# A change to a kernel

A Trainium2 kernel in raw Bass. Each change is traced through the code before it is run; then its result is given, and at the end why.

## The inputs

From the reference program:

~~~python
kernel_name = 'mk_seq_postln_d1_jaxref_r4_b829c3'
~~~

The reference program's inputs, by name, type and shape:

~~~text
L0_attn_x: float32 [8, 512, 256]
L0_attn_norm1_w: float32 [256]
L0_attn_norm1_b: float32 [256]
L0_attn_gate_w: float32 [256, 512]
L0_attn_gate_b: float32 [512]
L0_attn_state_w: float32 [256, 256]
L0_attn_state_b: float32 [256]
L0_attn_out_w: float32 [256, 256]
L0_attn_out_b: float32 [256]
L0_attn_norm2_w: float32 [256]
L0_attn_norm2_b: float32 [256]
L0_attn_mlp_w1: float32 [256, 1024]
L0_attn_mlp_b1: float32 [1024]
L0_attn_mlp_w2: float32 [1024, 256]
L0_attn_mlp_b2: float32 [256]
L0_ffn_ln_gamma: float32 [256]
L0_ffn_ln_beta: float32 [256]
L0_ffn_abel_w: float32 [256, 256]
L0_ffn_abel_b: float32 [256]
L0_ffn_moe_gate_w: float32 [256, 8]
L0_ffn_moe_gate_b: float32 [8]
L0_ffn_ew1: float32 [8, 256, 512]
L0_ffn_eb1: float32 [8, 512]
L0_ffn_ew2: float32 [8, 512, 256]
L0_ffn_eb2: float32 [8, 256]
L0_ffn_gens: float32 [3, 256, 256]
L0_ffn_gc_w: float32 [512, 1]
L0_ffn_gc_b: float32 [1]
~~~

## The kernel

This version passes the check below. Parts that the changes do not touch are left out, as marked.

~~~python
import concourse.bass as bass
from concourse import mybir
from contextlib import ExitStack
F32 = mybir.dt.float32
BF16 = mybir.dt.bfloat16
I32 = mybir.dt.int32
U32 = mybir.dt.uint32
ALU = mybir.AluOpType
ACT = mybir.ActivationFunctionType
AX = mybir.AxisListType
P = 128
BATCHES, TOKENS, D = 8, 512, 256
KC = D // P
TT = TOKENS // P
# ... lines 15 to 18 left out
FC = FE // P
# ... lines 20 to 23 left out
REGION = NTILES * P
HOME, FIRST = 2 * D, 2 * D + 2
# ... lines 26 to 32 stand in the diff
def split_product(nc, dst, lhs, rhs, terms, start=True, stop=True):
    n, last = 0, None
    total = 3 * terms
    for k in range(terms):
        for a, b in ((0, 0), (0, 1), (1, 0)):
            last = nc.tensor.matmul(dst, lhs(a, k), rhs(b, k), start=start and n == 0,
# ... lines 39 to 41 left out
GENS = 3
SQ_MAX = 20
R177 = 177.0 ** 0.5
C3 = 2.0 / 3.0
C1, C2 = C3 * (1 + R177) / 88, C3 * (1 + R177) / 352
C4 = (-271 + 29 * R177) / (315 * C3)
C5, C6 = 11 * (-1 + R177) / (1260 * C3), 11 * (-9 + R177) / (5040 * C3)
C7 = (89 - R177) / (5040 * C3 * C3)
CY2 = (857 - 58 * R177) / 630
def phase_a(nc, t, kept, scratch, added):
    (ident, gamma, beta, wdense, wtop, gate_part, tef, tile_expert, tile_row, nowhere, turnmat) = [kept[n] for n in (
        "ident", "gamma", "beta", "wdense", "wtop", "gate_part", "tef", "tile_expert", "tile_row", "nowhere", "turnmat")]
    ab_dram, abx_dram, zs_dram = scratch["abel"], scratch["abx"], scratch["zs"]
    ctx = ExitStack()
    with ctx:
        def sb(name, shape, dt=F32):
            return ctx.enter_context(nc.sbuf_tensor(name, shape, dt))
# ... lines 59 to 61 left out
        def sem(name):
            used.append(ctx.enter_context(nc.semaphore(name)))
            return used[-1]
        neg_half = sb("neg_half", [P, 2 * TT])
        eps_t = sb("eps_t", [P, TT])
        n1w, n1b = sb("n1w", [P, KC]), sb("n1b", [P, KC])
# ... lines 68 to 72 left out
        state_b_row = sb("state_b_row", [P, D])
        vectors = [(n1w, "n1w"), (n1b, "n1b"), (n2w, "n2w"), (n2b, "n2b"), (gate_b, "gate_b"),
# ... lines 75 to 82 left out
        weights = [(gate_w, "gate_w", KC, 2 * D), (state_w, "state_w", KC, D), (out_w, "out_w", KC, D),
# ... lines 84 to 87 left out
        mean_b = sb("mean_b", [P, 1])
# ... lines 89 to 101 left out
        x_in = sb("x_in", [P, 2, TT, D])
        x_ob = sb("x_ob", [P, TT, D])
        x_res = sb("x_res", [P, 2, TT, D])
        st1, mv1, rs1 = sb("st1", [P, TT, 6]), sb("mv1", [P, TT, 2]), sb("rs1", [P, TT])
# ... lines 106 to 108 left out
        z1 = sb("z1", [P, TT, D])
        xn = sb("xn", [P, KC, TOKENS])
        xn_s = sb("xn_s", [P, 2, KC, TOKENS], BF16)
# ... lines 112 to 127 left out
        MAT = GENS * KC * D
# ... lines 129 to 134 left out
        A, A2, U, L, X, aT = [shared[:, n * MAT:(n + 1) * MAT].rearrange("p (g k d) -> p g k d", g=GENS, k=KC)
                              for n in range(6)]
# ... lines 137 to 143 stand in the diff
        abx = staged[:, 0, TT * D:2 * TT * D].rearrange("p (t d) -> p t d", t=TT)
        z4T_s = staged[:, 1, TT * D:2 * TT * D].bitcast(BF16).rearrange("p (k n) -> p k n", k=2 * KC)
# ... lines 146 to 164 left out
        bank = [pb(f"bank{k}", [P, 512]) for k in range(8)]
        def token_pair(k):
            return bank[k][:, :].rearrange("p (t d) -> p t d", t=2)
        vec_in, w_head, w_tail = sem("vec_in"), sem("w_head"), sem("w_tail")
        w_in = [sem("w_in_even"), sem("w_in_odd")]
        mean_done, ident_done = sem("mean_done"), sem("ident_done")
        x_loaded = sem("x_loaded")
        st1_r, mv1_r, ve1_r, rs1_r, z1_r = [sem(n) for n in ("st1_r", "mv1_r", "ve1_r", "rs1_r", "z1_r")]
        st2_r, mv2_r, ve2_r, rs2_r, z2_r = [sem(n) for n in ("st2_r", "mv2_r", "ve2_r", "rs2_r", "z2_r")]
        st3_r, mv3_r, ve3_r, rs3_r, z4_r = [sem(n) for n in ("st3_r", "mv3_r", "ve3_r", "rs3_r", "z4_r")]
        zT_done, xn_r, xn_head, xn_tail = [sem(n) for n in ("zT_done", "xn_r", "xn_head", "xn_tail")]
        gate_done, g_r, xg_r, g_head, g_tail, gg_head, gg_tail = [sem(n) for n in (
            "gate_done", "g_r", "xg_r", "g_head", "g_tail", "gg_head", "gg_tail")]
        zz_done, az_r, rz_r, ez_r, lz_r, delta_r, decay_r = [sem(n) for n in (
            "zz_done", "az_r", "rz_r", "ez_r", "lz_r", "delta_r", "decay_r")]
# ... lines 180 to 194 left out
        lg_r, picked_r, rank_done, pos_r, first_r, home_r, seen_r, route_r = [sem(n) for n in (
            "lg_r", "picked_r", "rank_done", "pos_r", "first_r", "home_r", "seen_r", "route_r")]
# ... lines 197 to 202 stand in the diff
        LAST = BATCHES - 1
        LAG = 2
        def mat(k):
            return bank[k][:, :].rearrange("p (c d) -> p c d", c=KC)
        block = ctx.enter_context(nc.Block())
        @block.sync
        def _(sp):
            def load_x(i, par):
                wait(sp, z1_r, TT * (i - 1))
                sp.dma_start(x_in[:, par], t["x"][i].rearrange("(t p) d -> p t d", p=P)).then_inc(x_loaded, 16)
            def lay_biases(i, par):
                wait(sp, x1_r, 2 * i)
                sp.dma_start(x_ob[:, :, :], row4("out_b_row")).then_inc(ob_set, 16)
                wait(sp, v_r, 2 * (i - 1))
                sp.dma_start(x_res[:, par], row4("mlp_b2_row")).then_inc(b2_set, 16)
# ... lines 218 to 230 left out
                sp.dma_start(abx_dram[j].rearrange("(t p) d -> p t d", p=P), abx).then_inc(abx_stored, 16)
            sp.dma_start(A, t["gens"].rearrange("g (k p) n -> p g k n", p=P)).then_inc(gens_in, 16)
# ... lines 233 to 254 stand in the diff
                if i >= LAG:
                    turn_rows(i - LAG)
# ... lines 257 to 264 left out
        def _(pool):
            nc.gpsimd.memset(ident[:, :], 0.0).then_inc(ident_done, 1)
            nc.gpsimd.memset(neg_half[:, :], -0.5)
            nc.gpsimd.memset(eps_t[:, :], EPS).then_inc(ident_done, 1)
            pool.wait_ge(ident_done, 2)
            nc.gpsimd.affine_select(out=ident[:, :], in_=ident[:, :], compare_op=ALU.not_equal, fill=1.0,
                                    base=0, pattern=[[-1, P]], channel_multiplier=1).then_inc(ident_done, 1)
# ... lines 272 to 277 stand in the diff
            nc.gpsimd.memset(rows[:, :, :, HOME:ROW], 0.0)
            nc.gpsimd.memset(ones[:, :], 1.0).then_inc(const_r, 1)
# ... lines 280 to 283 left out
            for e in range(NE):
                nc.gpsimd.memset(ebase[:, e:e + 1], float(e * REGION // P)).then_inc(const_r, 1)
# ... lines 286 to 290 left out
            pool.wait_ge(fill_r, 1)
            nc.gpsimd.memset(fill[:, :, HOME:HOME + 2].bitcast(I32), NOWHERE).then_inc(fill_r, 1)
# ... lines 293 to 303 stand in the diff
                                        ve3[:, :, :].rearrange("p a t -> p (a t)"), neg_half[:, :], ALU.pow)\
                    .then_inc(rs3_r, 1)
            def add_x(i, par):
                src = t["x"][i].rearrange("(t p) d -> p t d", p=P)
                pool.wait_ge(ob_set, 16 * i + 16)
                nc.gpsimd.dma_start(x_ob[:, :, :], src, accum_op=ALU.add).then_inc(xob_r, 16)
                pool.wait_ge(b2_set, 16 * i + 16)
                nc.gpsimd.dma_start(x_res[:, par], src, accum_op=ALU.add).then_inc(xb2_r, 16)
            def add_x1(j, par):
                pool.wait_ge(x1_r, 2 * j + 2)
                pool.wait_ge(xb2_r, 16 * j + 16)
                nc.gpsimd.dma_start(x_res[:, par], x1[:, :, :], accum_op=ALU.add).then_inc(xres_r, 16)
            def send(j):
# ... lines 317 to 319 left out
                nc.gpsimd.iota(rows[:, j % 2, :, HOME:HOME + 2].bitcast(I32), [[P, TT], [0, 1]], base=j * TOKENS,
# ... lines 321 to 325 left out
                for r in range(2):
                    for n in range(TT):
                        nc.gpsimd.indirect_dma_start(
# ... lines 329 to 335 stand in the diff
                add_x(i, i % 2)
                if i < LAST:
                    rstd(mv1, ve1_r, rs1, rs1_r, mv1_r, i + 1)
                if i > 0:
                    rstd3(i - 1)
                rstd(mv2, ve2_r, rs2, rs2_r, mv2_r, i)
# ... lines 342 to 350 left out
        def _(act):
            def weight_heads(ns):
                for n in ns:
                    tile, _, k, width = weights[n]
                    act.wait_ge(w_in[n % 2], 16 * (n // 2) + 16)
                    nc.scalar.activation(tile[:, 0],
                                         staged[:, n % 2, 0:k * width].rearrange("p (k n) -> p k n", k=k),
                                         ACT.Copy).then_inc(w_head, 1)
# ... lines 359 to 390 stand in the diff
                    wait(act, g_tail if c < KC else gg_tail, i)
                    dst = g if c < KC else gg
                    nc.scalar.activation(dst[:, c % KC], bank[c][:, :], ACT.Silu,
                                         bias=gate_b[:, c:c + 1]).then_inc(g_r, 1)
                act.wait_ge(g_r, 4 * i + 4)
                wait(act, b_done, 2 * i)
                nc.scalar.activation(gg_s[:, 0], gg[:, :, :], ACT.Copy).then_inc(gg_head, 1)
            def norm2(j):
                for c in range(KC):
                    act.wait_ge(z2T_done, 2 * j + c + 1)
                    wait(act, xn2_tail, j)
                    nc.scalar.activation(xn2[:, c], bank[5 + c][:, :], ACT.Identity, bias=n2b[:, c:c + 1],
                                         scale=n2w[:, c:c + 1]).then_inc(xn2_r, 1)
            def magnitudes(i):
                act.wait_ge(zz_done, i + 1)
                wait(act, delta_r, i)
                nc.scalar.activation(az[:, :], bank[4][:, :], ACT.Abs, bias=mean_b[:, :]).then_inc(az_r, 1)
                nc.scalar.activation(rz[:, :], bank[4][:, :], ACT.Relu, bias=mean_b[:, :]).then_inc(rz_r, 1)
            def decays(i):
                nc.scalar.preload_act_table_set("natural_log_exp_and_others")
                act.wait_ge(az_r, i + 1)
                nc.scalar.activation(az[:, :], az[:, :], ACT.Exp, scale=-1.0).then_inc(ez_r, 1)
                act.wait_ge(ez_r, i + 1)
                nc.scalar.activation(az[:, :], az[:, :], ACT.Ln, bias=1.0).then_inc(lz_r, 1)
                act.wait_ge(delta_r, i + 1)
                wait(act, y_r, 2 * i)
                nc.scalar.activation(decay[:, :], delta[:, :], ACT.Exp, scale=-1.0).then_inc(decay_r, 1)
            def gelus(j, ks):
                for k in ks:
                    act.wait_ge(m_done, HC * j + k + 1)
                    wait(act, h_tail, HC * j + k + 1 - HR)
                    nc.scalar.activation(hf[:, k % HR], bank[5 + (2 + k) % 3][:, :], ACT.Gelu,
                                         bias=mlp_b1[:, k:k + 1]).then_inc(hf_r, 1)
                    act.wait_ge(hf_r, HC * j + k + 1)
                    nc.scalar.activation(h_s[:, 0, k], hf[:, k % HR], ACT.Copy).then_inc(h_head, 1)
            def us(i):
                for c in range(KC):
                    act.wait_ge(u_done, 2 * i + c + 1)
                    wait(act, q_r, 2 * i)
                    nc.scalar.activation(u[:, c], bank[c][:, :], ACT.Identity,
                                         bias=state_b[:, c:c + 1]).then_inc(u_r, 1)
            def y_heads(i):
                act.wait_ge(y_r, 2 * i + 2)
                wait(act, out_done, 2 * i)
                nc.scalar.activation(y_s[:, 0], y[:, :, :], ACT.Copy).then_inc(y_head, 1)
            def row_heads(j):
# ... lines 437 to 439 left out
                nc.scalar.activation(rows[:, j % 2, :, 0:D], z4[:, :, :], ACT.Copy).then_inc(rows_head, 1)
            def branch_gelus(j):
                wait(act, ab_stored[j % 2], 16 * (j // 2))
                wait(act, part_r, TT * (j - 1))
                wait(act, abx_r, TT * (j - 1))
# ... lines 445 to 457 stand in the diff
                    if i >= LAG:
# ... lines 459 to 469 stand in the diff
            gelus(LAST, range(0, HC // 2))
            branch_gelus(LAST - 1)
# ... lines 472 to 477 left out
        def _(dve):
# ... lines 479 to 485 left out
            def link(*ins):
                mark(*ins)
                after_mark()
            def absolute_rows(m, n):
                nc.vector.tensor_reduce(rows_sum[:, n], m.rearrange("p g k n -> p (g k) n"), AX.X, ALU.add,
# ... lines 491 to 502 stand in the diff
                    src = staged[:, n % 2, 0:k * width].rearrange("p (k n) -> p k n", k=k)
                    if name == "state_w":
                        dve.wait_ge(w_in[n % 2], 16 * (n // 2) + 16)
                        nc.vector.reduce_sum(mean_col[:, :], src, AX.X).then_inc(mean_done, 1)
                    dve.wait_ge(w_head, n + 1)
# ... lines 508 to 517 stand in the diff
            link(*[nc.vector.tensor_scalar(hits[:, n], thr[:, n], norm_all[:, n:n + 1], None, ALU.is_lt)
                   for n in range(2)])
            nc.vector.reduce_sum(hit[:, :], hits[:, :, :], AX.X).then_inc(sq_r, 1)
            dve.wait_ge(sq_r, 1)
# ... lines 522 to 552 stand in the diff
                                    1.0 / D, None, ALU.mult).then_inc(mean_done, 1)
            dve.wait_ge(mean_done, 4)
            nc.vector.tensor_copy(mean_w[:, 0], mean_full[:, :, :]).then_inc(mean_done, 1)
# ... lines 556 to 574 stand in the diff
                    nc.vector.scalar_tensor_tensor(tok_l[:, k], tok_f[:, k], gamma[:, k:k + 1], tok_h[:, k, 0:TW],
                                                   ALU.mult, ALU.subtract).then_inc(tok_r, 1)
# ... lines 577 to 580 left out
                nc.vector.tensor_tensor(tok_bf[:, :], tok_b[:, :], bank[5][0:1, 0:TW], ALU.add).then_inc(bias_r, 1)
# ... lines 582 to 584 left out
                nc.vector.tensor_tensor(tok_bl[:, :], tok_bf[:, :], bias2[0:1, 0:TW], ALU.subtract)\
                    .then_inc(bias_r, 1)
                dve.wait_ge(const_r, 4 + NE + 4)
                link(nc.vector.tensor_copy(iota8[:, :], iota8i[:, :]),
# ... lines 589 to 619 stand in the diff
                    dve.wait_ge(xob_r, 16 * j + 16)
                    wait(dve, xres_r, 16 * j)
# ... lines 622 to 624 left out
                stats(x1, st2, st2_r, mv2, mv2_r, j)
            def norm2_rows(j):
                wait(dve, z2T_done, 2 * j)
                dve.wait_ge(rs2_r, j + 1)
                normalise(z2, x1, mv2, rs2, z2_r)
            def norm2_split(j):
                dve.wait_ge(xn2_r, 2 * j + 2)
                wait(dve, m_done, HC * j)
                split(xn2_s, xn2[:, :, :], xn2_head, xn2_tail, j)
            def gates(i):
                dve.wait_ge(g_r, 4 * i + 2)
                nc.vector.tensor_tensor(g[:, :, :], g[:, :, :], xn[:, :, :], ALU.mult).then_inc(xg_r, 1)
                dve.wait_ge(xg_r, i + 1)
                wait(dve, u_done, 2 * i)
                split(g_s, g[:, :, :], g_head, g_tail, i)
            def gate_tails(i):
                dve.wait_ge(gg_head, i + 1)
                nc.vector.tensor_tensor(gg_s[:, 1], gg[:, :, :], gg_s[:, 0], ALU.subtract).then_inc(gg_tail, 1)
# ... lines 643 to 648 left out
            def gelu_tail(j, k):
                dve.wait_ge(h_head, HC * j + k + 1)
                nc.vector.tensor_tensor(h_s[:, 1, k], hf[:, k % HR], h_s[:, 0, k], ALU.subtract).then_inc(h_tail, 1)
            def scans(i):
                for c in range(KC):
                    dve.wait_ge(b_done, 2 * i + c + 1)
                    dve.wait_ge(u_r, 2 * i + c + 1)
                    nc.vector.scalar_tensor_tensor(q[:, c], bank[2 + c][:, :], state_b[:, c:c + 1], u[:, c],
                                                   ALU.add, ALU.mult).then_inc(q_r, 1)
                for c in range(KC):
                    dve.wait_ge(q_r, 2 * i + c + 1)
                    nc.vector.tensor_tensor(q[:, c], q[:, c], delta[:, :], ALU.mult).then_inc(dq_r, 1)
# ... lines 661 to 667 left out
                nc.vector.tensor_tensor(y_s[:, 1], y[:, :, :], y_s[:, 0], ALU.subtract).then_inc(y_tail, 1)
            def norm3(j, par):
# ... lines 670 to 680 left out
                nc.vector.tensor_scalar(ve3[:, 0], mv3[:, :, 1], 0.25, 0.25 * EPS, ALU.mult, ALU.add).then_inc(ve3_r, 1)
# ... lines 682 to 692 left out
            def logit_rows(j):
                for n in range(TT):
                    dve.wait_ge(gelu_r, TT * j + n + 1)
                    nc.vector.tensor_copy(logits[:, n], bank[n][:, D:TW]).then_inc(lg_r, 1)
                dve.wait_ge(lg_r, 2 * TT * j + TT)
                for n in range(TT):
                    nc.vector.tensor_tensor(logits[:, n], logits[:, n], bank[n][:, TW:TW + NE], ALU.add).then_inc(lg_r, 1)
# ... lines 700 to 741 left out
            def dots(j):
                wait(dve, part_r, TT * j)
                for n in range(TT):
                    dve.wait_ge(gelu_r, TT * j + n + 1)
                    nc.vector.scalar_tensor_tensor(scrap[:, n], abel[j % 2][:, n], 1.0, gc1_row[:, :], ALU.mult,
                                                   ALU.mult, accum_out=gate_part[:, j * TT + n:j * TT + n + 1])\
                        .then_inc(part_r, 1)
            def sums(j):
                wait(dve, abx_stored, 16 * j)
                for n in range(TT):
                    nc.vector.scalar_tensor_tensor(abx[:, n], v[:, n], rs3[:, 0, n:n + 1], abel[j % 2][:, n],
                                                   ALU.mult, ALU.add).then_inc(abx_r, 1)
            def routed(j, gj):
# ... lines 755 to 759 left out
                if j >= 0:
                    top_floats(j)
# ... lines 762 to 769 stand in the diff
                    row_tails(j)
                if i > 0:
                    norm2_split(i - 1)
                gates(i)
# ... lines 774 to 779 stand in the diff
                if j >= 0:
# ... lines 781 to 792 stand in the diff
                if i > 0:
# ... lines 794 to 846 left out
            link(nc.vector.tensor_scalar(nowhere[:, :, :], again[:, :, :], float(NOWHERE), None, ALU.mult))
# ... lines 848 to 850 left out
            link(nc.vector.tensor_scalar(wtop[:, 0], td[:, :], 1.0, None, ALU.add))
            link(nc.vector.reciprocal(wtop[:, 0], wtop[:, 0]))
            link(nc.vector.tensor_tensor(wtop[:, 1], td[:, :], wtop[:, 0], ALU.mult))
            link(nc.vector.tensor_tensor(wdense[:, :, :], oh[:, 0], over_e(wtop[:, 0]), ALU.mult),
                 nc.vector.tensor_tensor(wprod[:, :, :], oh[:, 1], over_e(wtop[:, 1]), ALU.mult))
            link(nc.vector.tensor_tensor(wdense[:, :, :], wdense[:, :, :], wprod[:, :, :], ALU.add))
        @block.tensor
        def _(pe):
            pe.wait_ge(ident_done, 3)
            def turn(src, banks, done):
                for c in range(KC):
                    for n in range(TT):
                        last = nc.tensor.transpose(bank[banks[c]][:, n * P:(n + 1) * P],
                                                   src[:, n, c * P:(c + 1) * P], ident[:, :])
                    last.then_inc(done, 1)
# ... lines 866 to 872 stand in the diff
                    if c >= KC:
                        wait(pe, x1_r, 2 * (i - 1) + c - KC + 1)
                    split_product(nc, bank[c][:, :], lambda s, k: gate_w[:, s, k, c * P:(c + 1) * P],
                                  lambda s, k: xn_s[:, s, k], KC).then_inc(gate_done, 1)
            def step_size(i):
# ... lines 878 to 880 left out
                split_product(nc, bank[4][:, :], lambda s, k: mean_w[:, s, k], lambda s, k: xn_s[:, s, k], KC)\
                    .then_inc(zz_done, 1)
            def turn2(j):
# ... lines 884 to 888 left out
                turn(z2, (5, 6), z2T_done)
# ... lines 890 to 970 left out
            def turn_mat(src, b, done):
                for m in range(KC):
                    for k in range(KC):
                        last = nc.tensor.transpose(mat(b)[:, k, m * P:(m + 1) * P], src[:, m, k * P:(k + 1) * P],
                                                   ident[:, :])
                last.then_inc(done, 1)
            def product(lhsT, rhs, b, done):
                for m in range(KC):
                    for k in range(KC):
# ... lines 980 to 986 stand in the diff
                    else:
                        pe.wait_ge(mat_r, n - GENS + s + 1)
# ... lines 989 to 1022 stand in the diff
                        branch(j, i)
                    mlp_up(i - 1, range(HC // 2, HC))
                states(i)
                if i > 0:
# ... lines 1027 to 1036 stand in the diff
            branch(LAST - 1, BATCHES)
            mlp_up(LAST, range(HC // 2, HC))
# ... lines 1039 to 1045 left out
            nc.tensor.matmul(bank[5][:, 0:NE], ones[:, :], seen[:, BATCHES % 2, :], start=True, stop=True)\
# ... lines 1047 to 1050 left out
def moe(nc, t, scratch, added, out):
    keep = ExitStack()
    with keep:
# ... lines 1054 to 1063 left out
        turnmat = ksb("turnmat", [P, KC, D])
# ... lines 1065 to 1071 left out
        neg_half = ksb("neg_half_b", [P, TT])
        eps_t = ksb("eps_t_b", [P, TT])
# ... lines 1074 to 1076 left out
def prepare(nc, t, kept):
    (ident, w1_s, w2_s, eb1, eb2r, eb2, gamma, beta, gc2_row, gc_b, neg_half, eps_t, turnmat) = [kept[n] for n in (
        "ident", "w1_s", "w2_s", "eb1", "eb2r", "eb2", "gamma", "beta", "gc2_row", "gc_b", "neg_half", "eps_t",
        "turnmat")]
    ctx = ExitStack()
    with ctx:
        def sb(name, shape, dt=F32):
            return ctx.enter_context(nc.sbuf_tensor(name, shape, dt))
        def pb(name, shape, dt=F32):
            return ctx.enter_context(nc.psum_tensor(name, shape, dt))
        def sem(name):
            return ctx.enter_context(nc.semaphore(name))
        bank = [pb(f"pbank{k}", [P, 512]) for k in range(8)]
# ... lines 1090 to 1093 left out
        vec_in = sem("p_vec_in")
# ... lines 1095 to 1100 left out
        vectors = [(eb1, "eb1"), (eb2, "eb2"), (gc2_row, "gc2_row"), (gc_b, "gc_b")]
# ... lines 1102 to 1106 left out
        def _(sp):
            def load_w1(e, par):
                wait(sp, w1_tail, KC * (e - 1))
                wait(sp, eb1_done, e - 1)
                sp.dma_start(w1_f[:, par].rearrange("p (k n) -> p k n", k=KC),
                             t["ew1"][e].rearrange("(k p) n -> p k n", p=P)).then_inc(w1_in[par], 16)
# ... lines 1113 to 1118 left out
            for tile, name in vectors:
                sp.dma_start(tile[:, :], t[name]).then_inc(vec_in, 16)
            sp.dma_start(eb2t[:, :, :], t["eb2t"].rearrange("(k p) n -> p k n", p=P)).then_inc(vec_in, 16)
# ... lines 1122 to 1125 left out
        def _(pool):
# ... lines 1127 to 1129 left out
        def _(act):
            def w1_heads(experts):
                for e in experts:
                    act.wait_ge(w1_in[e % 2], 16 * (e // 2) + 16)
                    for k in range(KC):
                        at = slice(e * (KC * FE) + k * FE, e * (KC * FE) + (k + 1) * FE)
                        nc.scalar.activation(w1_s[:, 0, at], w1_f[:, e % 2, k * FE:(k + 1) * FE], ACT.Copy,
                                             scale=gamma[:, k:k + 1]).then_inc(w1_head, 1)
# ... lines 1138 to 1145 left out
        def _(dve):
# ... lines 1147 to 1171 left out
        def _(pe):
# ... lines 1173 to 1198 left out
def experts(nc, kept, zs_dram, ys_dram):
# ... lines 1200 to 1202 left out
    with ctx:
        def sb(name, shape, dt=F32):
            return ctx.enter_context(nc.sbuf_tensor(name, shape, dt))
        def pb(name, shape, dt=F32):
            return ctx.enter_context(nc.psum_tensor(name, shape, dt))
        def sem(name):
            return ctx.enter_context(nc.semaphore(name))
# ... lines 1210 to 1235 left out
        def _(sp):
# ... lines 1237 to 1245 left out
        def _(pool):
# ... lines 1247 to 1259 left out
        def _(act):
            def gelus(q, k):
                par = k % 2
                e = act.value_load(tile_expert[0:1, bass.ds(q, 1)], min_val=0, max_val=NE - 1)
                for c in range(FC):
# ... lines 1265 to 1267 left out
                    nc.scalar.activation(hf[:, par, c], up_bank[par][c // 2][:, c % 2], ACT.Gelu,
                                         bias=eb1[:, bass.ds(e * FC + c, 1)]).then_inc(hf_r, 1)
            def results(q, k):
                par = k % 2
# ... lines 1272 to 1283 left out
        def _(dve):
# ... lines 1285 to 1298 left out
            def split_hidden(q, k):
                par = k % 2
# ... lines 1301 to 1313 left out
        def _(pe):
            def up(q, r, e):
                par = r % 2
# ... lines 1317 to 1325 left out
            def down(q, r, e):
                par = r % 2
# ... lines 1328 to 1341 left out
def combine(nc, kept, ab_dram, abx_dram, ys_dram, out):
    ident, eb2r, gc2_row, gc_b, neg_half, eps_t, wdense, wtop, gate_part = [kept[n] for n in (
# ... lines 1344 to 1346 left out
    with ctx:
        def sb(name, shape, dt=F32):
            return ctx.enter_context(nc.sbuf_tensor(name, shape, dt))
        def pb(name, shape, dt=F32):
            return ctx.enter_context(nc.psum_tensor(name, shape, dt))
        def sem(name):
            return ctx.enter_context(nc.semaphore(name))
# ... lines 1354 to 1363 left out
        st, mv, rs = sb("st_c", [P, TT, 6]), sb("mv_c", [P, 2, TT, 2]), sb("rs_c", [P, 2, TT])
# ... lines 1365 to 1397 left out
            def rstd(b):
                pool.wait_ge(mv_r, TT * b + TT)
                wait(pool, res_r, TT * (b - 1))
                nc.gpsimd.tensor_tensor(rs[:, b % 2], mv[:, b % 2, :, 1], eps_t[:, :], ALU.add).then_inc(ve_r, 1)
                pool.wait_ge(ve_r, b + 1)
                nc.gpsimd.tensor_tensor(rs[:, b % 2], rs[:, b % 2], neg_half[:, :], ALU.pow).then_inc(rs_r, 1)
# ... lines 1404 to 1420 left out
            def gates(b):
                act.wait_ge(sum_r, b + 1)
                nc.scalar.activation(gate[:, b % 2], s2[:, b % 2], ACT.Sigmoid, bias=gc_b[:, :]).then_inc(gate_r, 1)
# ... lines 1424 to 1441 left out
            def turn(b):
                wait(pe, wdT_r, b - 1)
                for n in range(TT):
                    last = nc.tensor.transpose(wdT_bank[b % 2][0:NE, n * P:(n + 1) * P], wdense[:, b * TT + n, :],
                                               ident[:, :])
                last.then_inc(wdT_done, 1)
# ... lines 1448 to 1514 left out
def kernel(**inputs):
# ... lines 1516 to 1524 left out
    L, F = "L0_attn_", "L0_ffn_"
# ... lines 1526 to 1555 left out
~~~

## The check

Each version is built for the chip and then run in the instruction-level simulator with its race detector on. The run must end, and the outputs must be finite and agree with the reference within bounds. A version can fail by a data race, a semaphore race, a deadlock, NaN or inf, wrong values, a read of memory that it has not written, or a refusal by the build. The simulator fills memory that was never written with NaN and refuses most reads of bytes that still belong to an earlier tile.

## Change 1, to the kernel above

~~~diff
--- before.py
+++ after.py
@@ -26,7 +26,6 @@
 ROW = 2 * D + 16
 TW = D + NE
 NOWHERE = 1 << 20
-WEIGHTS_AT = ((0, 1), (2, 3), (4,))
 def wait(eng, sem, value):
     if not isinstance(value, int) or value > 0:
         eng.wait_ge(sem, value)
@@ -137,7 +136,10 @@
         thr = sb("thr", [P, 2, SQ_MAX - 1])
         rows_sum, hits = sb("rows_sum", [P, 2, GENS * KC]), sb("hits", [P, 2, SQ_MAX - 1])
         norm, norm_all = sb("norm", [P, 2]), sb("norm_all", [P, 2])
-        hit, sq_f, sq_i = sb("hit", [P, 2]), sb("sq_f", [P, 3]), sb("sq_i", [P, 3], I32)
+        hit, sq_f, sq_i = sb("hit", [P, 2]), sb("sq_f", [P, 4]), sb("sq_i", [P, 4], I32)
+        coef, scaled = sb("coef", [P, 5]), sb("scaled", [P, 5])
+        COEFS = (C2 / C1, C1 / C3, C7 * C3 / C5, CY2, C3 * C5)
+        T2, QX = (C6 - C7 * C3) / (C7 * C3), C4 * C3 / CY2
         rows = sb("rows", [P, 2, TT, ROW], BF16)
         scrap = sb("scrap", [P, TT, D])
         abel = [staged[:, k, 0:TT * D].rearrange("p (t d) -> p t d", t=TT) for k in range(2)]
@@ -197,6 +199,7 @@
         gap_r, gap_exp, cnt_done = sem("gap_r"), sem("gap_exp"), sem("cnt_done")
         gens_in, thr_r, norm_r, all_norm, sq_r, mat_r, turned, aT_r, prod_done = [sem(n) for n in (
             "gens_in", "thr_r", "norm_r", "all_norm", "sq_r", "mat_r", "turned", "aT_r", "prod_done")]
+        coef_r, rhs_r = sem("coef_r"), sem("rhs_r")
         pair_turned, pair_r, pair_done, turnmat_r = [sem(n) for n in (
             "pair_turned", "pair_r", "pair_done", "turnmat_r")]
         fill_r, zs_filled = sem("fill_r"), sem("zs_filled")
@@ -233,22 +236,31 @@
             load_x(0, 0)
             for tile, name in vectors:
                 sp.dma_start(tile[:, :], t[name]).then_inc(vec_in, 16)
-            for n, (_, name, k, width) in enumerate(weights):
+            def load_weight(n):
+                _, name, k, width = weights[n]
                 wait(sp, w_tail, n - 1)
                 sp.dma_start(staged[:, n % 2, 0:k * width].rearrange("p (k n) -> p k n", k=k),
                              t[name].rearrange("(k p) n -> p k n", p=P)).then_inc(w_in[n % 2], 16)
+            load_weight(0)
+            load_weight(1)
             sp.dma_start(tok_f[:, :, 0:D], t["abel_w"].rearrange("(k p) n -> p k n", p=P)).then_inc(tok_in, 16)
             sp.dma_start(tok_f[:, :, D:TW], t["mgw"].rearrange("(k p) n -> p k n", p=P)).then_inc(tok_in, 16)
             sp.dma_start(tok_b[:, 0:D], t["abel_b"][0:1, :]).then_inc(tok_in, 16)
             sp.dma_start(tok_b[:, D:TW], t["mgb"][0:1, :]).then_inc(tok_in, 16)
+            load_weight(2)
+            lay_biases(0, 0)
+            load_x(1, 1)
             sp.wait_ge(fill_r, 2)
             for e in range(NE):
                 sp.dma_start(zs_dram[e * REGION:e * REGION + SLOT, :].rearrange("(s p) d -> p s d", p=P),
                              fill[:, :, :]).then_inc(zs_filled, 16)
+            load_weight(3)
+            load_weight(4)
             for i in range(BATCHES):
-                lay_biases(i, i % 2)
-                if i < LAST:
-                    load_x(i + 1, 1 - i % 2)
+                if i > 0:
+                    lay_biases(i, i % 2)
+                    if i < LAST:
+                        load_x(i + 1, 1 - i % 2)
                 if i == 0:
                     sp.wait_ge(bias_r, 3)
                     sp.dma_start(bias2[1:2, 0:TW], tok_bl[:, :]).then_inc(bias_set, 16)
@@ -272,6 +284,14 @@
             for k in range(SQ_MAX - 1):
                 nc.gpsimd.memset(thr[:, 0, k:k + 1], float(2 ** (k + 1))).then_inc(thr_r, 1)
                 nc.gpsimd.memset(thr[:, 1, k:k + 1], float(4 ** k)).then_inc(thr_r, 1)
+            for k, c in enumerate(COEFS):
+                nc.gpsimd.memset(coef[:, k:k + 1], float(c)).then_inc(coef_r, 1)
+            def rstd(mv, ve_r, rs, rs_r, mv_r, b):
+                pool.wait_ge(mv_r, TT * b + TT)
+                nc.gpsimd.tensor_tensor(rs[:, :], mv[:, :, 1], eps_t[:, :], ALU.add).then_inc(ve_r, 1)
+                pool.wait_ge(ve_r, b + 1)
+                nc.gpsimd.tensor_tensor(rs[:, :], rs[:, :], neg_half[:, 0:TT], ALU.pow).then_inc(rs_r, 1)
+            rstd(mv1, ve1_r, rs1, rs1_r, mv1_r, 0)
             pool.wait_ge(norm_r, 4)
             nc.gpsimd.partition_all_reduce(norm_all[:, :], norm[:, :], P, bass.bass_isa.ReduceOp.max)\
                 .then_inc(all_norm, 1)
@@ -293,11 +313,6 @@
             pool.wait_ge(const_r, 2)
             nc.gpsimd.affine_select(out=tri[:, :], in_=tri[:, :], compare_op=ALU.is_gt, fill=0.0,
                                     base=0, pattern=[[1, P]], channel_multiplier=-1).then_inc(const_r, 1)
-            def rstd(mv, ve_r, rs, rs_r, mv_r, b):
-                pool.wait_ge(mv_r, TT * b + TT)
-                nc.gpsimd.tensor_tensor(rs[:, :], mv[:, :, 1], eps_t[:, :], ALU.add).then_inc(ve_r, 1)
-                pool.wait_ge(ve_r, b + 1)
-                nc.gpsimd.tensor_tensor(rs[:, :], rs[:, :], neg_half[:, 0:TT], ALU.pow).then_inc(rs_r, 1)
             def rstd3(j):
                 pool.wait_ge(ve3_r, 2 * j + 2)
                 nc.gpsimd.tensor_tensor(rs3[:, :, :].rearrange("p a t -> p (a t)"),
@@ -329,7 +344,6 @@
                             out=zs_dram[:, :],
                             out_offset=bass.IndirectOffsetOnAxis(ap=pos[:, r, j * TT + n:j * TT + n + 1], axis=0),
                             in_=rows[:, j % 2, n, :], in_offset=None).then_inc(sent[j % 2], 16)
-            rstd(mv1, ve1_r, rs1, rs1_r, mv1_r, 0)
             for i in range(BATCHES):
                 if i > 0:
                     add_x1(i - 1, 1 - i % 2)
@@ -359,32 +373,35 @@
             def turned_copy(n, s):
                 act.wait_ge(turned, n + 1)
                 nc.scalar.activation(aT[:, s], mat(s), ACT.Copy).then_inc(aT_r, 1)
-            for r in range(3):
-                weight_heads(WEIGHTS_AT[r])
+            def norm1(i):
+                for c in range(KC):
+                    act.wait_ge(zT_done, 2 * i + c + 1)
+                    wait(act, xg_r, i)
+                    wait(act, xn_tail, i)
+                    nc.scalar.activation(xn[:, c], bank[6 + c if i == 0 else c][:, :], ACT.Identity,
+                                         bias=n1b[:, c:c + 1], scale=n1w[:, c:c + 1]).then_inc(xn_r, 1)
+            def pair_copy(n):
+                act.wait_ge(pair_turned, n + 1)
+                nc.scalar.activation(aT[:, n], mat(6), ACT.Copy).then_inc(pair_r, 1)
+            for s in range(GENS):
+                turned_copy(s, s)
+            weight_heads((0, 1))
+            for r in (1, 2):
                 for s in range(GENS):
                     turned_copy(r * GENS + s, s)
-            act.wait_ge(sq_r, 5)
+            weight_heads((2,))
+            act.wait_ge(vec_in, 16 * len(vectors))
+            norm1(0)
+            act.wait_ge(sq_r, 6)
             squarings = act.value_load(sq_i[0:1, 0:1], min_val=1, max_val=SQ_MAX)
             with act.Fori(0, squarings) as k:
                 for s in range(GENS):
                     turned_copy(k * GENS + (3 * GENS + s), s)
-            for n in range(GENS - 1):
-                act.wait_ge(pair_turned, n + 1)
-                nc.scalar.activation(aT[:, n], mat(n), ACT.Copy).then_inc(pair_r, 1)
-            act.wait_ge(vec_in, 16 * len(vectors))
-            act.wait_ge(mean_done, 5)
             def token_weights():
                 act.wait_ge(tok_in, 64)
                 for k in range(KC):
                     nc.scalar.activation(tok_h[:, k, 0:TW], tok_f[:, k], ACT.Copy, scale=gamma[:, k:k + 1])\
                         .then_inc(tok_head, 1)
-            def norm1(i):
-                for c in range(KC):
-                    act.wait_ge(zT_done, 2 * i + c + 1)
-                    wait(act, xg_r, i)
-                    wait(act, xn_tail, i)
-                    nc.scalar.activation(xn[:, c], bank[c][:, :], ACT.Identity, bias=n1b[:, c:c + 1],
-                                         scale=n1w[:, c:c + 1]).then_inc(xn_r, 1)
             def silus(i):
                 for c in range(2 * KC):
                     act.wait_ge(gate_done, 4 * i + c + 1)
@@ -445,13 +462,14 @@
                 for n in range(TT):
                     act.wait_ge(ab_done, TT * j + n + 1)
                     nc.scalar.activation(abel[j % 2][:, n], bank[n][:, 0:D], ACT.Gelu).then_inc(gelu_r, 1)
-            norm1(0)
             for i in range(BATCHES):
                 silus(i)
                 if i >= LAG:
                     row_heads(i - LAG)
                 if i > 0:
                     norm2(i - 1)
+                if i == 0:
+                    act.wait_ge(mean_done, 2)
                 magnitudes(i)
                 if i > 0:
                     gelus(i - 1, range(0, HC // 2))
@@ -459,11 +477,17 @@
                         branch_gelus(i - LAG)
                     gelus(i - 1, range(HC // 2, HC))
                 else:
+                    pair_copy(0)
                     token_weights()
+                    weight_heads((3,))
                 decays(i)
                 us(i)
+                if i == 0:
+                    pair_copy(1)
                 if i < LAST:
                     norm1(i + 1)
+                if i == 0:
+                    weight_heads((4,))
                 y_heads(i)
             row_heads(LAST - 1)
             norm2(LAST)
@@ -491,12 +515,6 @@
                                         apply_absolute_value=True).then_inc(norm_r, 1)
                 dve.wait_ge(norm_r, 2 * n + 1)
                 nc.vector.reduce_max(norm[:, n:n + 1], rows_sum[:, n], AX.X).then_inc(norm_r, 1)
-            dve.wait_ge(gens_in, 16)
-            absolute_rows(A, 0)
-            dve.wait_ge(vec_in, 16 * len(vectors))
-            nc.vector.reduce_sum(mean_b[:, :], state_b_row[:, :], AX.X).then_inc(mean_done, 1)
-            dve.wait_ge(mean_done, 1)
-            nc.vector.tensor_scalar(mean_b[:, :], mean_b[:, :], 1.0 / D, None, ALU.mult).then_inc(mean_done, 1)
             def weight_tails(ns):
                 for n in ns:
                     tile, name, k, width = weights[n]
@@ -508,10 +526,46 @@
                     nc.vector.tensor_tensor(tile[:, 1], src, tile[:, 0], ALU.subtract).then_inc(w_tail, 1)
             def stt(dst, x, c, z):
                 return nc.vector.scalar_tensor_tensor(dst, x, c, z, ALU.mult, ALU.add)
-            weight_tails(WEIGHTS_AT[0])
-            for s in range(GENS):
+            def stats(src, st, st_r, mv, mv_r, b):
+                for n in range(TT):
+                    nc.vector.bn_stats(st[:, n], src[:, n]).then_inc(st_r, 1)
+                dve.wait_ge(st_r, TT * b + TT)
+                for n in range(TT):
+                    nc.vector.bn_aggr(mv[:, n], st[:, n]).then_inc(mv_r, 1)
+            def normalise(dst, src, mv, rs, done):
+                for n in range(TT):
+                    nc.vector.tensor_scalar(dst[:, n], src[:, n], mv[:, n, 0:1], rs[:, n:n + 1],
+                                            ALU.subtract, ALU.mult).then_inc(done, 1)
+            def split(dst, src, head, tail, b):
+                nc.vector.tensor_copy(dst[:, 0], src).then_inc(head, 1)
+                dve.wait_ge(head, b + 1)
+                nc.vector.tensor_tensor(dst[:, 1], src, dst[:, 0], ALU.subtract).then_inc(tail, 1)
+            def norm1_stats(i, par):
+                dve.wait_ge(x_loaded, 16 * i + 16)
+                wait(dve, rs1_r, i)
+                stats(x_in[:, par], st1, st1_r, mv1, mv1_r, i)
+            def norm1_rows(i, par):
+                wait(dve, zT_done, 2 * i)
+                dve.wait_ge(rs1_r, i + 1)
+                normalise(z1, x_in[:, par], mv1, rs1, z1_r)
+            def norm1(i, par):
+                norm1_stats(i, par)
+                norm1_rows(i, par)
+            def norm1_split(i):
+                dve.wait_ge(xn_r, 2 * i + 2)
+                wait(dve, zz_done, i)
+                split(xn_s, xn[:, :, :], xn_head, xn_tail, i)
+            def square_copy(s):
                 dve.wait_ge(prod_done, s + 1)
-                link(nc.vector.tensor_copy(A2[:, s], mat(3 + s)))
+                nc.vector.tensor_copy(A2[:, s], mat(3 + s)).then_inc(mat_r, 1)
+            dve.wait_ge(gens_in, 16)
+            absolute_rows(A, 0)
+            norm1_stats(0, 0)
+            square_copy(0)
+            norm1_rows(0, 0)
+            square_copy(1)
+            square_copy(2)
+            dve.wait_ge(mat_r, GENS)
             absolute_rows(A2, 1)
             dve.wait_ge(thr_r, 2 * (SQ_MAX - 1))
             dve.wait_ge(all_norm, 1)
@@ -522,31 +576,45 @@
             nc.vector.scalar_tensor_tensor(sq_f[:, 0:1], hit[:, 1:2], 1.0, hit[:, 0:1], ALU.add, ALU.max)\
                 .then_inc(sq_r, 1)
             dve.wait_ge(sq_r, 2)
-            for n in range(2):
+            for n in range(3):
                 nc.vector.tensor_scalar(sq_f[:, n + 1:n + 2], sq_f[:, 0:1], -float((n + 1) * 2 ** 23),
                                         float(127 * 2 ** 23), ALU.mult, ALU.add).then_inc(sq_r, 1)
-            dve.wait_ge(sq_r, 4)
+            dve.wait_ge(sq_r, 5)
             nc.vector.tensor_copy(sq_i[:, :], sq_f[:, :]).then_inc(sq_r, 1)
-            dve.wait_ge(sq_r, 5)
+            dve.wait_ge(sq_r, 6)
+            dve.wait_ge(coef_r, len(COEFS))
+            scale = sq_i[:, 1:2].bitcast(F32)
+            link(nc.vector.tensor_scalar(scaled[:, 0:4], coef[:, 0:4], scale, None, ALU.mult),
+                 nc.vector.tensor_scalar(scaled[:, 4:5], coef[:, 4:5], sq_i[:, 3:4].bitcast(F32), None, ALU.mult))
             for s in range(GENS):
-                link(nc.vector.tensor_scalar(A[:, s], A[:, s], sq_i[:, 1:2].bitcast(F32), None, ALU.mult),
-                     nc.vector.tensor_scalar(A2[:, s], A2[:, s], sq_i[:, 2:3].bitcast(F32), None, ALU.mult))
-                link(nc.vector.tensor_scalar(U[:, s], A[:, s], C1, None, ALU.mult))
-                stt(U[:, s], A2[:, s], C2, U[:, s]).then_inc(mat_r, 1)
-            weight_tails(WEIGHTS_AT[1])
+                stt(U[:, s], A2[:, s], scaled[:, 0:1], A[:, s]).then_inc(rhs_r, 1)
+            weight_tails((0,))
             for s in range(GENS):
                 dve.wait_ge(prod_done, GENS + s + 1)
-                link(stt(L[:, s], A2[:, s], C3, mat(3 + s)),
-                     nc.vector.tensor_scalar(U[:, s], A[:, s], C5, None, ALU.mult))
-                link(stt(U[:, s], A2[:, s], C6 - C7 * C3, U[:, s]))
-                stt(U[:, s], L[:, s], C7, U[:, s]).then_inc(mat_r, 1)
-            weight_tails(WEIGHTS_AT[2])
+                stt(L[:, s], mat(3 + s), scaled[:, 1:2], A2[:, s]).then_inc(mat_r, 1)
+                dve.wait_ge(mat_r, GENS + s + 1)
+                link(stt(U[:, s], A2[:, s], T2, L[:, s]))
+                stt(U[:, s], U[:, s], scaled[:, 2:3], A[:, s]).then_inc(rhs_r, 1)
             for s in range(GENS):
-                link(stt(X[:, s], A2[:, s], CY2, A[:, s]))
-                link(stt(X[:, s], L[:, s], C4, X[:, s]))
+                link(stt(X[:, s], L[:, s], QX, A2[:, s]))
+                link(stt(X[:, s], X[:, s], scaled[:, 3:4], A[:, s]))
+                link(nc.vector.tensor_scalar(X[:, s], X[:, s], scale, None, ALU.mult))
             for s in range(GENS):
                 dve.wait_ge(prod_done, 2 * GENS + s + 1)
-                nc.vector.tensor_tensor(X[:, s], X[:, s], mat(3 + s), ALU.add).then_inc(mat_r, 1)
+                stt(X[:, s], mat(3 + s), scaled[:, 4:5], X[:, s]).then_inc(mat_r, 1)
+            norm1_split(0)
+            squarings = dve.value_load(sq_i[0:1, 0:1], min_val=1, max_val=SQ_MAX)
+            with dve.Fori(0, squarings) as k:
+                for s in range(GENS):
+                    dve.wait_ge(prod_done, k * GENS + (3 * GENS + s + 1))
+                    stt(X[:, s], X[:, s], 2.0, mat(3 + s)).then_inc(mat_r, 1)
+            dve.wait_ge(mat_r, squarings * GENS + 3 * GENS)
+            link(nc.vector.tensor_tensor(L[:, 0], X[:, 0], X[:, 1], ALU.add))
+            dve.wait_ge(vec_in, 16 * len(vectors))
+            nc.vector.reduce_sum(mean_b[:, :], state_b_row[:, :], AX.X).then_inc(mean_done, 1)
+            dve.wait_ge(mean_done, 1)
+            nc.vector.tensor_scalar(mean_b[:, :], mean_b[:, :], 1.0 / D, None, ALU.mult).then_inc(mean_done, 1)
+            weight_tails((1,))
             dve.wait_ge(mean_done, 3)
             nc.vector.tensor_scalar(mean_full[:, :, :],
                                     mean_col[:, :].rearrange("p (k a) -> p k a", a=1).to_broadcast([P, KC, P]),
@@ -556,19 +624,15 @@
             dve.wait_ge(mean_done, 5)
             nc.vector.tensor_tensor(mean_w[:, 1], mean_full[:, :, :], mean_w[:, 0], ALU.subtract)\
                 .then_inc(mean_done, 1)
-            squarings = dve.value_load(sq_i[0:1, 0:1], min_val=1, max_val=SQ_MAX)
-            with dve.Fori(0, squarings) as k:
-                for s in range(GENS):
-                    dve.wait_ge(prod_done, k * GENS + (3 * GENS + s + 1))
-                    stt(X[:, s], X[:, s], 2.0, mat(3 + s)).then_inc(mat_r, 1)
-            dve.wait_ge(mat_r, squarings * GENS + 3 * GENS)
-            link(nc.vector.tensor_tensor(L[:, 0], X[:, 0], X[:, 1], ALU.add))
-            dve.wait_ge(pair_done, 1)
-            link(nc.vector.tensor_tensor(L[:, 0], L[:, 0], mat(3 + 0), ALU.add))
-            dve.sem_inc(turnmat_r, 1)
-            link(nc.vector.tensor_tensor(L[:, 1], L[:, 0], X[:, 2], ALU.add))
-            dve.wait_ge(pair_done, 2)
-            nc.vector.tensor_tensor(turnmat[:, :, :], L[:, 1], mat(3 + 1), ALU.add).then_inc(turnmat_r, 1)
+            weight_tails((2,))
+            def pair_sum():
+                dve.wait_ge(pair_done, 1)
+                link(nc.vector.tensor_tensor(L[:, 0], L[:, 0], mat(7), ALU.add))
+                dve.sem_inc(turnmat_r, 1)
+                link(nc.vector.tensor_tensor(L[:, 1], L[:, 0], X[:, 2], ALU.add))
+            def turn_matrix():
+                dve.wait_ge(pair_done, 2)
+                nc.vector.tensor_tensor(turnmat[:, :, :], L[:, 1], mat(7), ALU.add).then_inc(turnmat_r, 1)
             def token_weights():
                 for k in range(KC):
                     dve.wait_ge(tok_head, k + 1)
@@ -589,31 +653,6 @@
                      nc.vector.tensor_copy(iota16[:, :], iota16i[:, :]),
                      nc.vector.tensor_copy(iotaq[:, :], iotaqi[:, :]),
                      nc.vector.tensor_copy(iotap[:, :], iotapi[:, :]))
-            def stats(src, st, st_r, mv, mv_r, b):
-                for n in range(TT):
-                    nc.vector.bn_stats(st[:, n], src[:, n]).then_inc(st_r, 1)
-                dve.wait_ge(st_r, TT * b + TT)
-                for n in range(TT):
-                    nc.vector.bn_aggr(mv[:, n], st[:, n]).then_inc(mv_r, 1)
-            def normalise(dst, src, mv, rs, done):
-                for n in range(TT):
-                    nc.vector.tensor_scalar(dst[:, n], src[:, n], mv[:, n, 0:1], rs[:, n:n + 1],
-                                            ALU.subtract, ALU.mult).then_inc(done, 1)
-            def split(dst, src, head, tail, b):
-                nc.vector.tensor_copy(dst[:, 0], src).then_inc(head, 1)
-                dve.wait_ge(head, b + 1)
-                nc.vector.tensor_tensor(dst[:, 1], src, dst[:, 0], ALU.subtract).then_inc(tail, 1)
-            def norm1(i, par):
-                dve.wait_ge(x_loaded, 16 * i + 16)
-                wait(dve, rs1_r, i)
-                stats(x_in[:, par], st1, st1_r, mv1, mv1_r, i)
-                wait(dve, zT_done, 2 * i)
-                dve.wait_ge(rs1_r, i + 1)
-                normalise(z1, x_in[:, par], mv1, rs1, z1_r)
-            def norm1_split(i):
-                dve.wait_ge(xn_r, 2 * i + 2)
-                wait(dve, zz_done, i)
-                split(xn_s, xn[:, :, :], xn_head, xn_tail, i)
             def norm2(j):
                 for h in range(2):
                     dve.wait_ge(out_done, 2 * j + h + 1)
@@ -762,8 +801,6 @@
                     one_hots(j)
                     dots(j)
                     picks(j)
-            norm1(0, 0)
-            norm1_split(0)
             for i in range(BATCHES):
                 j = i - LAG
                 if j >= 0:
@@ -774,6 +811,8 @@
                 gate_tails(i)
                 if i > 0:
                     routed(j, i - 1)
+                else:
+                    pair_sum()
                 deltas(i)
                 if i < LAST:
                     norm1(i + 1, 1 - i % 2)
@@ -781,12 +820,17 @@
                     sums(j)
                 if i == 0:
                     token_weights()
+                    weight_tails((3,))
                 scans(i)
+                if i == 0:
+                    turn_matrix()
                 if j >= 0:
                     places(j)
                     count_on(j)
                 if i < LAST:
                     norm1_split(i + 1)
+                if i == 0:
+                    weight_tails((4,))
                 if i > 0:
                     norm3(i - 1, 1 - i % 2)
                 norm2(i)
@@ -866,7 +910,7 @@
             def turn1(i):
                 pe.wait_ge(z1_r, TT * i + TT)
                 wait(pe, u_r, 2 * i)
-                turn(z1, (0, 1), zT_done)
+                turn(z1, (6, 7) if i == 0 else (0, 1), zT_done)
             def gates(i):
                 pe.wait_ge(xn_tail, i + 1)
                 for c in range(2 * KC):
@@ -980,7 +1024,7 @@
                         last = nc.tensor.matmul(mat(b)[:, m], lhsT[:, k, m * P:(m + 1) * P], rhs[:, k],
                                                 start=k == 0, stop=k == KC - 1)
                 last.then_inc(done, 1)
-            def exponential_round(n, lhs, rhs):
+            def exponential_round(n, lhs, rhs, paired=False):
                 for s in range(GENS):
                     if isinstance(n, int) and n == 0:
                         pe.wait_ge(gens_in, 16)
@@ -989,34 +1033,47 @@
                     turn_mat(lhs[:, s], s, turned)
                 for s in range(GENS):
                     pe.wait_ge(aT_r, n + s + 1)
+                    if paired:
+                        pe.wait_ge(rhs_r, n - GENS + s + 1)
                     product(aT[:, s], rhs[:, s], GENS + s, prod_done)
-            for r, (lhs, rhs) in enumerate(((A, A), (A2, U), (L, U))):
-                exponential_round(r * GENS, lhs, rhs)
-            pe.wait_ge(sq_r, 5)
+            def first_pair():
+                turn_mat(X[:, 0], 6, pair_turned)
+            def first_product():
+                pe.wait_ge(pair_r, 1)
+                product(aT[:, 0], X[:, 1], 7, pair_done)
+            def second_pair():
+                pe.wait_ge(turnmat_r, 1)
+                turn_mat(L[:, 0], 6, pair_turned)
+            def second_product():
+                pe.wait_ge(pair_r, 2)
+                product(aT[:, 1], X[:, 2], 7, pair_done)
+            exponential_round(0, A, A)
+            exponential_round(GENS, A2, U, True)
+            exponential_round(2 * GENS, L, U, True)
+            turn1(0)
+            pe.wait_ge(sq_r, 6)
             squarings = pe.value_load(sq_i[0:1, 0:1], min_val=1, max_val=SQ_MAX)
             with pe.Fori(0, squarings) as k:
                 exponential_round(k * GENS + 3 * GENS, X, X)
             pe.wait_ge(mat_r, squarings * GENS + 3 * GENS)
-            turn_mat(X[:, 0], 0, pair_turned)
-            pe.wait_ge(pair_r, 1)
-            product(aT[:, 0], X[:, 1], GENS, pair_done)
-            pe.wait_ge(turnmat_r, 1)
-            turn_mat(L[:, 0], 1, pair_turned)
-            pe.wait_ge(pair_r, 2)
-            product(aT[:, 1], X[:, 2], GENS + 1, pair_done)
-            turn1(0)
             for i in range(BATCHES):
                 j = i - LAG
                 if i == 0:
+                    pe.wait_ge(w_tail, 1)
+                gates(i)
+                if i == 0:
+                    pe.wait_ge(mean_done, 6)
+                if i == 1:
                     pe.wait_ge(turnmat_r, 2)
                     pe.wait_ge(w_tail, len(weights))
-                    pe.wait_ge(mean_done, 6)
-                gates(i)
                 if i > 0:
                     turn2(i - 1)
                 step_size(i)
                 if i == 0:
+                    first_pair()
                     token_bias()
+                    first_product()
+                    pe.wait_ge(w_tail, 2)
                 else:
                     mlp_up(i - 1, range(0, HC // 2))
                     if j >= 0:
@@ -1027,10 +1084,15 @@
                     mlp_down(i - 1, (0,))
                 if j >= 0:
                     ranks(j)
+                if i == 0:
+                    second_pair()
                 if i < LAST:
                     turn1(i + 1)
                 if i > 0:
                     mlp_down(i - 1, (1,))
+                else:
+                    second_product()
+                    pe.wait_ge(w_tail, 3)
                 project(i)
             turn2(LAST)
             mlp_up(LAST, range(0, HC // 2))
~~~

### Trace

1. Hunks in order.
- `WEIGHTS_AT` is removed.
- `sq_f`/`sq_i` grow to [P, 4]; `coef`, `scaled` ([P, 5]) and Python constants are added.
- Semaphores `coef_r`, `rhs_r` are added.
- SP: loads become `load_weight(0..4)`, interleaved with token loads, `lay_biases(0, 0)`, `load_x(1, 1)` and the fill stores.
- Pool: five `coef` memsets; `rstd(mv1, ..., 0)` moves ahead of the all-reduce.
- ACT: `norm1(0)` reads banks 6/7 before the squarings; heads 3 and 4 and both pair copies move into batch 0.
- DVE: matrices stay unscaled; helpers, first norm, tails, mean work, `pair_sum` and `turn_matrix` move.
- PE: `turn1(0)` uses banks 6/7, pair products move into batch 0, and the weight waits are spread out.

2. Do the exponential numbers agree? Let s = 2^-q, with raw A', A2'. First `U` is A' + (C2/C1)s·A2', which is old U/(C1·s). Its product times C1·s/C3 plus A2' gives L' = L/(C3·s²). The second U' is A' + (C7·C3/C5)s(T2·A2' + L'), which is old U/(C5·s). X is s(A' + CY2·s(A2' + QX·L')), and the last product carries C3·C5·s³. `COEFS` supplies these in order. `sq_i[:, 3:4]` holds (127 - 3q)·2^23; at q = 20 the exponent field is 67, a normal float, and the fp32 arithmetic is exact. The algebra closes.

3. Counts of `sq_r`: `reduce_sum(hit)` 1, `sq_f[:, 0:1]` 2, three scales 3 to 5, copy 6. ACT, PE and DVE wait for 6 before `value_load`. `coef` is written by Pool and guarded by `wait_ge(coef_r, len(COEFS))`; `scaled` is linked before use. The scalars are fp32 [P, 1] pointers, which the Trainium skill allows on VectorE, in its page on scalar operands.

4. Counts of `mat_r`: square copies 1..3, L 4..6, X 7..9. Round n = 3 waits s+1, n = 6 waits s+4, and the loop at k = 0 waits s+7. `rhs_r` runs 1..3 then 4..6; `n - GENS + s + 1` gives exactly those for n = 3 and 6. Can DVE overwrite U while PE reads it? The second write follows `wait_ge(prod_done, GENS + s + 1)`, which is that slice's product. L is awaited by `wait_ge(mat_r, GENS + s + 1)` before its read. Each product bank 3+s was evacuated before the next round, whose transposes wait on the matching `mat_r`.

5. Early norm. `norm1_stats(0, 0)` needs `x_loaded` 16, from SP's early `load_x(0, 0)`. Pool's `rstd` waits `mv1_r` 4 and raises `rs1_r`; DVE then normalises. Pool has not yet waited on `norm_r` 4, so there is no cycle: DVE needs only `rs1_r` 1 to go on to the copies and row sums. `neg_half` and `eps_t` precede the `ident_done` 2 wait, and each core wrote its own partitions.

6. Banks 6/7 at the start. `turn1(0)` waits `z1_r` 4; ACT waits `zT_done` 1 and 2 and, before reading `n1w`, `vec_in`. ACT's completed reads raise `xn_r` 2, DVE splits and raises `xn_tail` 1, and PE `gates(0)` waits for that before `first_pair` rewrites bank 6. So the bank 6 and 7 reuse is ordered.

7. Weight chain. SP's load 2 waits `w_tail` 1. That comes from DVE `weight_tails((0,))`, needing head 1, which ACT issues after copies 0..2. Load 3 waits `w_tail` 2 from the tail after the squarings; load 4 waits 3 from `weight_tails((2,))`. Head 2 needs `w_in_even` 32, head 3 `w_in_odd` 32, head 4 `w_in_even` 48. Each parity has its next load issued only after the previous tail. Neither `lay_biases(0, 0)` nor `load_x(1, 1)` has a positive wait, and SP's fill wait is fed by Pool, whose all-reduce needs only early DVE work. SP reaches `bias_r` 3 after load 4, already released by tail 2.

8. Mean work. Sum and scale raise `mean_done` to 1, 2; `state_w`'s reduction to 3; `mean_full` 4; head 5; tail 6. ACT waits 2 for `mean_b`, PE waits 6 before `step_size`. DVE's `vec_in` wait precedes this, so `token_bias` is behind the vector loads through `mean_done` 6.

9. Pair products in batch 0. Is anything circular? PE: `gates`, `step_size`, `first_pair`, `token_bias`, `first_product`. ACT `pair_copy(0)` follows `magnitudes(0)`, whose inputs are done. DVE `pair_sum` waits `pair_done` 1 ahead of its `token_weights`. A wait on `tok_r` inside `token_bias` would close a cycle, but its lines are left out. DVE's consumer adds bank 5 to the unscaled `tok_b`, and nothing printed shows such a wait.

10. The second pair: DVE's linked add of `mat(7)` finishes before `sem_inc(turnmat_r, 1)`. PE waits for it before transposing `L[:, 0]` into bank 6, whose earlier reader is covered by `pair_r` 1. ACT reaches `pair_copy(1)` after `us(0)`; PE has issued `states(0)` and `second_pair`. `turn1(1)` waits `u_r` 2 and `z1_r` 8, both earlier in ACT and DVE order, so `second_product` follows. It may write bank 7 because `turnmat_r` 1 followed the read. DVE `scans(0)` precedes `turn_matrix`. Even if the unseen part of `scans` waits `y_head`, ACT reaches it through `norm1(1)` and head 4, neither of which needs `turn_matrix`.

11. Reuse after the squarings. `gates(0)` writes banks 0..3, `step_size` bank 4 and `token_bias` bank 5: ACT reads of 0..2 are covered by `aT_r`, DVE reads of 3..5 by the final `mat_r` wait. `project`'s banks are hidden; `gates` waits `x1_r` for c = 2, 3, which points to banks 2 and 3, away from bank 7. At i = 1 PE waits `turnmat_r` 2 before `turn2(0)` takes banks 5/6 and before the MLP takes bank 7.

12. `X`, `L` and `aT` now live through batch 0 in `shared`. Lines 129 to 134, which may place other tensors there, are left out; printed `x_in`, `z1`, `xn`, `xn_s` are separate allocations. `abel` and `abx` lie in `staged` and are first written for i at least 2, after `w_tail` 5 is awaited by PE at i = 1. Weight use is guarded: `w_tail` 1 before gates, 2 before states, 3 before project, 5 before MLP work.

13. Batch 0's end: DVE tail 4 follows head 4 and `norm1_split(1)`; `norm2(0)` then needs `project(0)`, which PE issues after `w_tail` 3. PE `gates(1)` waits `xn_tail` 2 and `x1_r`, both attainable, before `turnmat_r` 2. The loop then takes its former form.

14. No printed line yields a fault. The riskiest new access is bank 7 by `second_product`, closed by `turnmat_r` 1 and later `turnmat_r` 2. What remains uncertain is hidden: aliases of `shared` and the waits in `token_bias`. The forecast is that the version passes.

Verdict before the run: it passes the check (chance of passing: 81 in 100).

### Result

The version passed the check. It also gave the right result on a Trainium2 chip.

## Why change 1 passed

A near version failed with a data race:

~~~text
PsumBankConflict: PSUM bank conflict (core 0): PE WRITE(bank3) and the earlier DVE READ(bank3) both use PSUM bank 3, partitions 0-31, and nothing orders them: the earlier instruction is DVE instruction #66 and engine PE is only synchronized with DVE instructions through #65.
[cut]
~~~

From that version to this one:

~~~diff
--- before.py
+++ after.py
@@ -1038,5 +1038,4 @@
                     product(aT[:, s], rhs[:, s], GENS + s, prod_done)
             def first_pair():
-                pe.wait_ge(mat_r, squarings * GENS + 3 * GENS)
                 turn_mat(X[:, 0], 6, pair_turned)
             def first_product():
@@ -1057,4 +1056,5 @@
             with pe.Fori(0, squarings) as k:
                 exponential_round(k * GENS + 3 * GENS, X, X)
+            pe.wait_ge(mat_r, squarings * GENS + 3 * GENS)
             for i in range(BATCHES):
                 j = i - LAG
~~~

The easiest place to break was PE's entry into batch 0. In the squaring loop DVE reads `mat(3 + s)`, banks 3 to 5, and raises `mat_r`. Each next round waits for those reads, but the last round has no successor. `gates(0)` then writes banks 0 to 3, and `step_size` writes bank 4. The wait of `gates(0)` on `xn_tail` 1 does not help: `norm1_split(0)` stands before DVE's loop, and for `i == 0` the `x1_r` wait has no positive value.

This version puts `pe.wait_ge(mat_r, squarings * GENS + 3 * GENS)` after the loop and before the loop over the batches, so every DVE read has finished.

The near version had that wait only in `first_pair`, which runs after `gates(0)` and `step_size`. Its message gives the pair: PE writes bank 3, DVE #66 reads bank 3, and PE is synchronized only through #65. Likely #66 is the loop's `stt` on `mat(3)` and the write is the c = 3 product of `gates(0)`.

The near version on a chip: not run.

The trace in hindsight. Step 11 decided it: "DVE reads of 3..5 by the final `mat_r` wait" is the line whose later placement raced. 

Step 14 ranked bank 7 as riskiest; the near run shows bank 3 was the tighter place, though step 11 had closed it. The result settles, for this build and simulated run, the open doubts about aliases of `shared` and waits inside `token_bias`; the right result on the chip agrees.

Steps 9, 11 and 12 rested partly on left-out lines: the body of `token_bias`, the banks of `project`, and the placement in `shared`.

To carry over. When independent work is moved behind a PE and DVE loop that shares PSUM banks, check that PE's wait for the last round's DVE reads comes before the first new write to any of those banks, and that a wait on an earlier DVE result is not taken for it.
